# A change to a kernel

A Trainium2 kernel in Tile for eight cores. Each change is traced through the code before it is run; then its result is given, and at the end why.

## The inputs

From the reference program:

~~~python
kernel_name = 'mk_macaron_d1_jaxref_r8_b4f904'
~~~

The reference program's inputs, by name, type and shape, before any split over the cores:

~~~text
L0_attn_u: bfloat16 [8, 512, 128]
L0_attn_WA: bfloat16 [128, 128]
L0_attn_WB: bfloat16 [128, 128]
L0_attn_WAf: bfloat16 [128, 128]
L0_attn_WBf: bfloat16 [128, 128]
L0_attn_w1: bfloat16 [1, 128]
L0_attn_w2: bfloat16 [1, 128]
L0_attn_b: bfloat16 [1]
L0_attn_Wc: bfloat16 [1, 128]
L0_ffn_centroids: bfloat16 [64, 128]
L0_ffn_expert_biases: bfloat16 [64]
L0_ffn_Ws_up: bfloat16 [128, 64]
L0_ffn_Ws_down: bfloat16 [64, 128]
L0_ffn_W_up: bfloat16 [64, 128, 64]
L0_ffn_W_down: bfloat16 [64, 64, 128]
~~~

## The kernel

This version passes the check below. Lines that stand in the diff are not repeated here, as marked.

~~~python
import concourse.bass as bass
import concourse.tile as tile
from concourse import mybir
BF = mybir.dt.bfloat16
# ... lines 5 to 272 stand in the diff
~~~

## The check

Each version is built for the chip and then run in the instruction-level simulator with its race detector on. The run must end, and the outputs must be finite and agree with the reference within bounds. A version can fail by a data race, a semaphore race, a deadlock, NaN or inf, wrong values, a read of memory that it has not written, or a refusal by the build. The simulator fills memory that was never written with NaN and refuses most reads of bytes that still belong to an earlier tile. Tile gives a tile its slot at its first write; tiles of one tag take their slots in the order in which the code first writes them, while other ready work may be reordered; a deadlock over slots is found when the kernel is built. The race detector takes semaphore waits and drains, with what follows from them, as order. Queue order serves between TensorE's matmuls and transposes, except in the row-tile case below; on another engine it does not order a compute instruction's write after an earlier compute instruction's read, whatever the distance. It also counts as data races, when nothing orders them, two engines on one PSUM bank and 32-partition quadrant, reads included; two matmuls from different row tiles of one tiling mode into one bank and quadrant; and two Pool instructions in which different Q7 cores both read or both write the same 16 partitions, the cores being counted from each operand's start partition. A wait on an engine's compute instruction covers its earlier compute instructions. Most reads of SBUF or PSUM bytes last written under another tensor's name are refused, padding included.

## Change 1, to the kernel above

~~~diff
--- before.py
+++ after.py
@@ -5,268 +5,506 @@
 F32 = mybir.dt.float32
 ACT = mybir.ActivationFunctionType
 ALU = mybir.AluOpType
-NH = 2
-G = 6
+ET = mybir.EngineType
+G = 8
+POOL_UNITS = {10, 14, 20, 24, 28}
+SEQ1 = ((3, 0), (2, 0), (1, 0), (3, 1), (2, 1), (1, 1), (0, 0), (0, 1))
 def input_shard_spec():
     return {"L0_attn_u": (("core_a", "core_b", "hbm"), None, None)}
+class Sched:
+    def __init__(self, caps):
+        self.ops = []
+        self.caps = caps
+    def add(self, eng, dur, fn, deps=(), prio=0.0, acq=None, rel=(), name=""):
+        self.ops.append(dict(eng=eng, dur=dur, fn=fn, deps=[d for d in deps if d is not None], prio=prio,
+                             acq=acq, rel=rel, name=name))
+        return len(self.ops) - 1
+    def at(self, time):
+        return self.add(None, 0.0, None, prio=time)
+    def run(self):
+        ops = self.ops
+        n = len(ops)
+        fin = [None] * n
+        start = [None] * n
+        free = {}
+        slots = {r: [0.0] * k for r, k in self.caps.items()}
+        left = [len(o["deps"]) for o in ops]
+        users = [[] for _ in ops]
+        for i, o in enumerate(ops):
+            for d in o["deps"]:
+                users[d].append(i)
+        avail = set()
+        def lat(a, b):
+            if ops[a]["eng"] is None:
+                return 0.0
+            if ops[a]["eng"] == ops[b]["eng"]:
+                return 0.0 if ops[a]["eng"] == "PE" else 0.13
+            return 0.2
+        def done(i):
+            for u in users[i]:
+                left[u] -= 1
+                if left[u] == 0:
+                    avail.add(u)
+        for i, o in enumerate(ops):
+            if o["eng"] is None:
+                fin[i] = start[i] = o["prio"]
+        for i, o in enumerate(ops):
+            if o["eng"] is not None and left[i] == 0:
+                avail.add(i)
+        for i, o in enumerate(ops):
+            if o["eng"] is None:
+                done(i)
+        order = []
+        while avail:
+            best = None
+            per = {}
+            for i in avail:
+                o = ops[i]
+                r = max([fin[d] + lat(d, i) for d in o["deps"]], default=0.0)
+                if o["acq"]:
+                    s = slots[o["acq"]]
+                    if not s:
+                        continue
+                    r = max(r, min(s) + 0.2)
+                per.setdefault(o["eng"], []).append((max(r, free.get(o["eng"], 0.0)), o["prio"], i))
+            for e, c in per.items():
+                t0 = min(x[0] for x in c)
+                x = min((x for x in c if x[0] <= t0 + 0.02), key=lambda x: (x[1], x[2]))
+                if best is None or x[0] < best[0]:
+                    best = x
+            assert best is not None, "no op can be placed"
+            t, _, i = best
+            avail.remove(i)
+            o = ops[i]
+            start[i], fin[i] = t, t + o["dur"]
+            free[o["eng"]] = fin[i]
+            if o["acq"]:
+                s = slots[o["acq"]]
+                s.remove(min(s))
+            for r in o["rel"]:
+                slots[r].append(fin[i])
+            order.append(i)
+            done(i)
+        assert len(order) == sum(o["eng"] is not None for o in ops), "unplaced ops"
+        self.start, self.fin = start, fin
+        return order
+def program(nc, tc, ins, out, S, T):
+    cp, wp, hp, zp, yp, mp = T
+    def misc(shape, dtype, name):
+        return mp.tile(shape, dtype, tag="misc", name=name)
+    u_in = ins["L0_attn_u"]
+    t = {}
+    for nm, shape, dt in (
+        ("x_sb", [128, 4, 128], BF), ("wu", [128, 64, 64], BF), ("wd", [128, 2, 16, 128], BF),
+        ("wd2", [128, 32, 128], BF), ("wsu", [128, 64], BF), ("cent", [64, 128], BF), ("ebias", [1, 64], BF),
+        ("wsd", [128, 2, 128], BF), ("wb", [128, 2, 128], BF), ("wcol", [128, 2], BF), ("bcol", [128, 1], BF),
+        ("ident", [128, 130], BF), ("mhalf", [128, 4], F32), ("ones1", [1, 128], BF), ("edge", [128, 2, 128], BF),
+        ("uT", [128, 514], BF), ("centT", [128, 2, 64], BF), ("wext", [128, 2, 130], BF), ("d1", [128, 130], BF),
+        ("id2", [128, 130], BF), ("bh", [128, 1], F32), ("xnT1", [128, 4, 128], BF), ("xnT2", [128, 4, 128], BF),
+        ("gate1", [128, 2, 4, 128], BF), ("gate2", [128, 4, 128], BF), ("x1", [128, 4, 128], F32),
+        ("x2", [128, 4, 128], F32), ("xn0", [128, 4, 128], BF), ("st0", [128, 4, 6], F32), ("mv0", [128, 4, 2], F32),
+        ("rs0", [128, 4], F32), ("ve0", [128, 4], F32), ("th1", [128, 4, 64], F32), ("top1", [128, 4, 8], F32),
+        ("m1", [128, 4, 64], F32), ("sm1", [128, 4], F32), ("ri1", [128, 4], F32), ("cw1", [128, 4, 64, 4], BF),
+    ):
+        t[nm] = cp.tile(shape, dt, name=nm)
+    every = [cp.tile([128, 8, 128], BF, name=f"every{c}") for c in range(4)]
+    idn = t["ident"][:, 0:128]
+    wu_f = t["wu"][:].rearrange("d e f -> d (e f)")
+    wu_src = ins["L0_ffn_W_up"][:, :, :].rearrange("e d f -> d e f")
+    wd_src = ins["L0_ffn_W_down"][:, :, :].rearrange("(s e) (j k) d -> (e j) s k d", s=2, j=4)
+    wd2_src = ins["L0_ffn_W_down"][:, :, :].rearrange("e (j k) d -> (e j) k d", j=2)
+    nc.gpsimd.memset(t["wsd"][:], 0.0)
+    nc.sync.dma_start(out=t["x_sb"][:], in_=u_in[0].rearrange("(c p) d -> p c d", p=128))
+    nc.scalar.dma_start(out=t["cent"][:], in_=ins["L0_ffn_centroids"][:, :])
+    nc.sync.dma_start(out=t["wu"][:, 0:32], in_=wu_src[:, 0:32])
+    nc.scalar.dma_start(out=t["ebias"][:], in_=ins["L0_ffn_expert_biases"][:].unsqueeze(0))
+    nc.scalar.dma_start(out=t["wsu"][:], in_=ins["L0_ffn_Ws_up"][:, :])
+    nc.scalar.preload_act_table(ACT.Silu)
+    for q in range(2):
+        nc.sync.dma_start(out=t["wsd"][q * 64:(q + 1) * 64, q], in_=ins["L0_ffn_Ws_down"][:, :])
+    nc.sync.dma_start(out=t["wd"][:, 0], in_=wd_src[:, 0])
+    nc.sync.dma_start(out=t["wu"][:, 32:64], in_=wu_src[:, 32:64])
+    nc.sync.dma_start(out=t["wd"][:, 1], in_=wd_src[:, 1])
+    nc.sync.dma_start(out=t["wb"][:, 0], in_=ins["L0_attn_WB"][:, :])
+    nc.sync.dma_start(out=t["wb"][:, 1], in_=ins["L0_attn_WBf"][:, :])
+    nc.sync.dma_start(out=t["wcol"][:, 0:1], in_=ins["L0_attn_w1"][:, :].rearrange("a d -> d a"))
+    nc.sync.dma_start(out=t["wcol"][:, 1:2], in_=ins["L0_attn_w2"][:, :].rearrange("a d -> d a"))
+    nc.sync.dma_start(out=t["bcol"][:], in_=ins["L0_attn_b"][:].unsqueeze(0).to_broadcast([128, 1]))
+    for q in range(2):
+        nc.sync.dma_start(out=t["wd2"][:, q * 16:(q + 1) * 16], in_=wd2_src[:, q * 16:(q + 1) * 16])
+    a_x, a_cent, a_wsu, a_wu0, a_wd0, a_wu1, a_wd1, a_wb, a_wd2 = (
+        S.at(v) for v in (2.4, 3.0, 5.6, 5.5, 7.3, 10.2, 11.8, 13.5, 17.0))
+    A = S.add
+    def c_ident():
+        nc.gpsimd.memset(t["ident"][:], 1.0)
+        nc.gpsimd.affine_select(out=idn, in_=idn, compare_op=ALU.is_equal, fill=0.0, base=0, pattern=[[-1, 128]],
+                                channel_multiplier=1)
+        nc.gpsimd.memset(t["mhalf"][:], -0.5)
+        nc.gpsimd.memset(t["ones1"][:], 1.0)
+    o_id = A("POOL", 0.8, c_ident, prio=-10)
+    def c_zero():
+        nc.gpsimd.memset(t["edge"][:], 0.0)
+        nc.gpsimd.memset(t["uT"][:, 512:514], 0.0)
+    o_zero = A("POOL", 0.4, c_zero, [a_wu0], prio=30)
+    def f_bn(c):
+        return lambda: nc.vector.bn_stats(out=t["st0"][:, c], in_=t["x_sb"][:, c])
+    def f_ag(c):
+        return lambda: nc.vector.bn_aggr(out=t["mv0"][:, c], in_=t["st0"][:, c])
+    o = [A("DVE", 0.2, f_bn(c), [a_x], prio=-9) for c in range(4)]
+    o = [A("DVE", 0.075, f_ag(c), [o[c]], prio=-8) for c in range(4)]
+    def f_rs():
+        nc.gpsimd.tensor_scalar_add(t["ve0"][:], t["mv0"][:, :, 1], 1e-5)
+        nc.gpsimd.tensor_tensor(out=t["rs0"][:], in0=t["ve0"][:], in1=t["mhalf"][:], op=ALU.pow)
+    o_rs = A("POOL", 0.85, f_rs, o + [o_id], prio=-8)
+    def f_xn(c):
+        return lambda: nc.vector.tensor_scalar(
+            out=t["xn0"][:, c], in0=t["x_sb"][:, c], scalar1=t["mv0"][:, c, 0:1], scalar2=t["rs0"][:, c:c + 1],
+            op0=ALU.subtract, op1=ALU.mult)
+    o_xn = [A("DVE", 0.223, f_xn(c), [o_rs], prio=-7) for c in (3, 2, 1, 0)]
+    b = {}
+    def f_pc():
+        b["pc"] = misc([128, 64], BF, "pc")
+        nc.tensor.transpose(b["pc"][:], t["cent"][:], t["ident"][0:64, 0:64])
+    def f_centT():
+        nc.vector.tensor_copy(out=t["centT"][:], in_=b["pc"][:].unsqueeze(1).to_broadcast([128, 2, 64]))
+    o_pc = A("PE", 0.1, f_pc, [a_cent, o_id], prio=-9, acq="misc")
+    o_centT = A("DVE", 0.2, f_centT, [o_pc], prio=-8, rel=("misc",))
+    def f_pt0():
+        b["pt0"] = misc([128, 4, 128], BF, "pt0")
+        for c in (3, 2, 1, 0):
+            nc.tensor.transpose(b["pt0"][:, c], t["xn0"][:, c], idn)
+    o_pt0 = A("PE", 0.5, f_pt0, o_xn, prio=-7, acq="misc")
+    o_xT = A("ACT", 0.48, lambda: nc.scalar.copy(t["xnT1"][:], b["pt0"][:]), [o_pt0], prio=-7, rel=("misc",))
+    units = [("sh", 1, ((3, 2), (1, 0)))]
+    for c, s in SEQ1:
+        for g in range(2):
+            units.append(("g", 1, c, s, g))
+    for c in (3, 2, 1, 0):
+        for g in range(4):
+            if g == 2 and c in (3, 1):
+                units.append(("sh", 2, ((c, c - 1),)))
+            units.append(("g", 2, c, 0, g))
+    NU = len(units)
+    xT_op = {(1, c): o_xT for c in range(4)}
+    gate_op = {}
+    zt, ht, yt = {}, {}, {}
+    def u_prio(i):
+        return 5.0 + 0.92 * i
+    def r_pa():
+        b["pa"] = misc([128, 4, 2, 64], F32, "pa1")
+        for c in range(4):
+            nc.tensor.matmul(b["pa"][:, c], t["xnT1"][:, c], t["centT"][:], start=(c == 0), stop=False,
+                             skip_group_check=True)
+            nc.tensor.matmul(b["pa"][:, c, 1], t["ones1"][:], t["ebias"][:], start=False, stop=True,
+                             skip_group_check=True)
+    o_pa = A("PE", 0.8, r_pa, [o_xT, o_centT, a_wsu], prio=-6, acq="misc")
+    o_th = A("ACT", 0.27, lambda: nc.scalar.activation(t["th1"][:], b["pa"][:, :, 0], ACT.Tanh, scale=0.5), [o_pa],
+             prio=-6)
+    def r_max(c):
+        return lambda: nc.vector.max(out=t["top1"][:, c], in_=b["pa"][:, c, 1])
+    o_mx = [A("DVE", 0.131, r_max(c), [o_pa], prio=-6) for c in range(4)]
+    o_sg = A("POOL", 0.6, lambda: nc.gpsimd.tensor_scalar_add(t["th1"][:], t["th1"][:], 1.0), [o_th], prio=-6)
+    def r_sel(c):
+        return lambda: nc.vector.scalar_tensor_tensor(
+            out=t["m1"][:, c], in0=b["pa"][:, c, 1], scalar=t["top1"][:, c, 7:8], in1=t["th1"][:, c],
+            op0=ALU.is_ge, op1=ALU.mult, accum_out=t["sm1"][:, c:c + 1])
+    o_sel = [A("DVE", 0.196, r_sel(c), [o_mx[c], o_sg], prio=-5, rel=("misc",) if c == 3 else ()) for c in range(4)]
+    def r_ri():
+        nc.vector.tensor_scalar_add(t["sm1"][:], t["sm1"][:], 2e-8)
+        nc.vector.reciprocal(t["ri1"][:], t["sm1"][:])
+    o_ri = A("DVE", 0.3, r_ri, o_sel, prio=-5)
+    def r_cw(c):
+        return lambda: nc.vector.tensor_scalar_mul(
+            t["cw1"][:, c], t["m1"][:, c].unsqueeze(2).to_broadcast([128, 64, 4]), t["ri1"][:, c:c + 1])
+    o_cw = [A("DVE", 0.263, r_cw(c), [o_ri], prio=-5) for c in (3, 2, 1, 0)]
+    for s in range(2):
+        def r_pg(s=s):
+            b[f"pg{s}"] = misc([128, 4, 128], F32, f"pg1{s}")
+            for c in range(4):
+                nc.tensor.matmul(b[f"pg{s}"][:, c], t["cw1"][:, c, s * 32:(s + 1) * 32].rearrange("p e j -> p (e j)"),
+                                 idn, start=True, stop=True, skip_group_check=True)
+        def r_gt(s=s):
+            nc.vector.tensor_copy(out=t["gate1"][:, s], in_=b[f"pg{s}"][:])
+        o_pg = A("PE", 0.3, r_pg, o_cw, prio=-4 + s, acq="misc")
+        gate_op[1, s] = A("DVE", 0.6, r_gt, [o_pg], prio=-4 + s, rel=("misc",))
+    def w_pw():
+        b["pw"] = misc([128, 2, 128], BF, "pw")
+        for q in range(2):
+            nc.tensor.transpose(b["pw"][:, q], t["wb"][:, q], idn)
+    def w_ext():
+        nc.vector.tensor_sub(out=t["wext"][:, 0, 0:128], in0=b["pw"][:, 0], in1=idn)
+        nc.vector.tensor_copy(out=t["wext"][:, 1, 0:128], in_=b["pw"][:, 1])
+    def w_pv():
+        b["pv"] = misc([128, 2], F32, "pv")
+        for q in range(2):
+            nc.tensor.matmul(b["pv"][:, q:q + 1], t["wb"][:, q], t["wcol"][:, q:q + 1], start=True, stop=True)
+    def w_fin():
+        nc.gpsimd.tensor_scalar_mul(t["bh"][:], t["bcol"][:], 0.5)
+        nc.gpsimd.tensor_copy(out=t["id2"][:, 0:128], in_=idn)
+        nc.gpsimd.tensor_copy(out=t["id2"][:, 128:129], in_=t["wcol"][:, 1:2])
+        nc.gpsimd.tensor_scalar_mul(t["d1"][:, 0:128], t["wext"][:, 0, 0:128], -1.0)
+        nc.gpsimd.tensor_sub(out=t["d1"][:, 128:129], in0=t["wcol"][:, 0:1], in1=t["wext"][:, 0, 128:129])
+    o_pw = A("PE", 0.15, w_pw, [a_wb, o_id], prio=9, acq="misc")
+    o_we = A("DVE", 0.33, w_ext, [o_pw], prio=9, rel=("misc",))
+    o_pv = A("PE", 0.1, w_pv, [a_wb, o_we], prio=9, acq="misc")
+    o_wv = A("DVE", 0.07, lambda: nc.vector.tensor_copy(out=t["wext"][:, :, 128], in_=b["pv"][:]), [o_pv], prio=9,
+             rel=("misc",))
+    o_wf = A("POOL", 1.2, w_fin, [o_wv, o_zero], prio=12)
+    up_op, silu_op, gt_op, dn_op = {}, {}, {}, {}
+    y_state = {1: False, 2: False}
+    def mk_up(i):
+        un = units[i]
+        def fn():
+            z = zp.tile([128, G, 128], F32, tag="z", name=f"z{i}")
+            zt[i] = z
+            xt = t[f"xnT{un[1]}"]
+            if un[0] == "sh":
+                for n, pair in enumerate(un[2]):
+                    for q, c in enumerate(pair):
+                        nc.tensor.matmul(z[q * 64:(q + 1) * 64, n], t["wsu"][:], xt[:, c], start=True, stop=True,
+                                         skip_group_check=True)
+            else:
+                _, f, c, s, g = un
+                for j in range(G):
+                    if f == 1:
+                        o = s * 2048 + g * G + j
+                        w = wu_f[:, o:o + 2033:16]
+                    else:
+                        o = g * G + j
+                        w = wu_f[:, o:o + 4065:32]
+                    nc.tensor.matmul(z[:, j], w, xt[:, c], start=True, stop=True, skip_group_check=True)
+        return fn
+    def mk_silu(i):
+        un = units[i]
+        def fn():
+            h = hp.tile([128, G, 128], BF, tag="h", name=f"h{i}")
+            ht[i] = h
+            n = len(un[2]) if un[0] == "sh" else G
+            nc.scalar.activation(h[:, 0:n], zt.pop(i)[:, 0:n], ACT.Silu)
+        return fn
+    def mk_gate(i):
+        _, f, c, s, g = units[i]
+        gt = t["gate1"][:, s, c] if f == 1 else t["gate2"][:, c]
+        eng = nc.gpsimd if i in POOL_UNITS else nc.vector
+        def fn():
+            eng.tensor_tensor(out=ht[i][:], in0=ht[i][:], in1=gt.unsqueeze(1).to_broadcast([128, G, 128]),
+                              op=ALU.mult)
+        return fn
+    def mk_down(i, half):
+        un = units[i]
+        f = un[1]
+        def fn():
+            if not y_state[f]:
+                yt[f] = yp.tile([128, 4, 128], F32, tag="y", name=f"y{f}")
+            y, h = yt[f], ht[i]
+            if un[0] == "sh":
+                for n, pair in enumerate(un[2]):
+                    for q, c in enumerate(pair):
+                        nc.tensor.matmul(y[:, c], h[:, n], t["wsd"][:, q], start=not y_state[f], stop=False,
+                                         skip_group_check=True)
+                        y_state[f] = True
+            else:
+                _, _, c, s, g = un
+                for j in range(half * 4, half * 4 + 4):
+                    w = t["wd"][:, s, g * G + j] if f == 1 else t["wd2"][:, g * G + j]
+                    nc.tensor.matmul(y[:, c], h[:, j], w, start=not y_state[f], stop=False, skip_group_check=True)
+                    y_state[f] = True
+        return fn
+    def add_unit(i):
+        un = units[i]
+        f = un[1]
+        p = u_prio(i)
+        if un[0] == "sh":
+            cs = [c for pair in un[2] for c in pair]
+            dur, sd = 0.06 * len(cs), 0.05 + 0.107 * len(un[2])
+            deps = [xT_op[f, c] for c in cs] + [a_wsu]
+        else:
+            _, _, c, s, g = un
+            dur, sd = 0.45, 0.903
+            deps = [xT_op[f, c], a_wu0 if f == 1 and s == 0 else a_wu1]
+        if i:
+            deps.append(up_op[i - 1])
+        up_op[i] = A("PE", dur, mk_up(i), deps, prio=p - 2, acq="z", name=f"up{i}")
+        silu_op[i] = A("ACT", sd, mk_silu(i), [up_op[i]], prio=p, acq="h", rel=("z",), name=f"silu{i}")
+        ydep = list(x1_ops.values()) if f == 2 else []
+        if un[0] == "sh":
+            dn_op[i] = [A("PE", dur, mk_down(i, 0), [silu_op[i], a_wd0] + ydep, prio=p + 1, rel=("h",),
+                          name=f"dn{i}")]
+        else:
+            gk = (1, s) if f == 1 else (2, c)
+            pl = i in POOL_UNITS
+            gt_op[i] = A("POOL" if pl else "DVE", 2.05 if pl else 0.602, mk_gate(i), [silu_op[i], gate_op[gk]],
+                         prio=p + 1, name=f"gt{i}")
+            wdep = (a_wd0 if s == 0 else a_wd1) if f == 1 else a_wd2
+            d0 = A("PE", 0.225, mk_down(i, 0), [gt_op[i], wdep] + ydep, prio=p + 1, name=f"dn{i}")
+            d1 = A("PE", 0.225, mk_down(i, 1), [d0], prio=p + 1, rel=("h",), name=f"dn{i}b")
+            dn_op[i] = [d0, d1]
+    def unit_deps(f, c):
+        r = []
+        for i, un in enumerate(units):
+            if un[1] == f and i in dn_op and (un[0] == "sh" and any(c in q for q in un[2]) or
+                                              un[0] == "g" and un[2] == c):
+                r += dn_op[i]
+        return r
+    x1_ops = {}
+    edge_op = {}
+    uT_op = {}
+    def layernorm(xin, name, dep, p):
+        w = {}
+        def bn():
+            w["st"] = wp.tile([128, 6], F32, tag="st", name="st" + name)
+            w["mv"] = wp.tile([128, 2], F32, tag="mv", name="mv" + name)
+            nc.vector.bn_stats(out=w["st"][:], in_=xin)
+        def rs():
+            w["rs"] = wp.tile([128, 3], F32, tag="rs", name="rs" + name)
+            nc.gpsimd.tensor_scalar_add(w["rs"][:, 0:1], w["mv"][:, 1:2], 1e-5)
+            nc.gpsimd.tensor_tensor(out=w["rs"][:, 1:2], in0=w["rs"][:, 0:1], in1=t["mhalf"][:, 0:1], op=ALU.pow)
+            nc.gpsimd.tensor_scalar(out=w["rs"][:, 2:3], in0=w["mv"][:, 0:1], scalar1=w["rs"][:, 1:2], scalar2=-1.0,
+                                    op0=ALU.mult, op1=ALU.mult)
+        def xn():
+            w["xn"] = wp.tile([128, 128], BF, tag="xn", name="xn" + name)
+            nc.gpsimd.tensor_scalar(out=w["xn"][:], in0=xin, scalar1=w["rs"][:, 1:2], scalar2=w["rs"][:, 2:3],
+                                    op0=ALU.mult, op1=ALU.add)
+        o1 = A("DVE", 0.2, bn, [dep], prio=p)
+        o2 = A("DVE", 0.08, lambda: nc.vector.bn_aggr(out=w["mv"][:], in_=w["st"][:]), [o1], prio=p)
+        o3 = A("POOL", 1.15, rs, [o2], prio=p)
+        o4 = A("POOL", 0.42, xn, [o3], prio=p)
+        return w, o4
+    def mid(c, p):
+        bb = c * 128
+        w = {}
+        def f_x1():
+            nc.vector.scalar_tensor_tensor(out=t["x1"][:, c], in0=yt[1][:, c], scalar=0.5, in1=t["x_sb"][:, c],
+                                           op0=ALU.mult, op1=ALU.add)
+        x1_ops[c] = A("DVE", 0.2, f_x1, unit_deps(1, c), prio=p, name=f"x1_{c}")
+        ln, o_n = layernorm(t["x1"][:, c], f"a{c}", x1_ops[c], p)
+        def f_xu():
+            w["xu"] = wp.tile([128, 128], F32, tag="xu", name=f"xu{c}")
+            nc.gpsimd.tensor_add(out=w["xu"][:], in0=t["x1"][:, c], in1=ln["xn"][:])
+        o_xu = A("POOL", 0.4, f_xu, [o_n], prio=p + 3)
+        def f_pt():
+            w["pt"] = misc([128, 128], BF, f"pta{c}")
+            nc.tensor.transpose(w["pt"][:], ln["xn"][:], idn)
+        o_pt = A("PE", 0.06, f_pt, [o_n], prio=p, acq="misc")
+        uT_op[c] = A("ACT", 0.16, lambda: nc.scalar.copy(t["uT"][:, bb:bb + 128], w["pt"][:]), [o_pt], prio=p,
+                     rel=("misc",))
+        deps = [uT_op[c], o_wf]
+        if c < 3:
+            deps.append(uT_op[c + 1])
+        if c == 3:
+            deps.append(A("POOL", 0.13, lambda: nc.gpsimd.tensor_copy(out=t["edge"][:, 1, 127:128],
+                                                                      in_=t["uT"][:, 511:512]), [uT_op[3], o_zero],
+                          prio=p))
+        if c == 0:
+            deps.append(A("POOL", 0.13, lambda: nc.gpsimd.tensor_copy(out=t["edge"][:, 0, 0:1], in_=t["uT"][:, 0:1]),
+                          [uT_op[0], o_zero], prio=p))
+        def f_ps():
+            w["ps"] = misc([128, 130], F32, f"ps{c}")
+            mm = [(t["uT"][:, bb:bb + 128], t["wext"][:, 0, 0:129]),
+                  (t["uT"][:, bb + 1:bb + 129], t["wext"][:, 1, 0:129])]
+            if c == 0:
+                mm.append((t["edge"][:, 0], t["d1"][:, 0:129]))
+            if c == 3:
+                mm.append((t["edge"][:, 1], t["id2"][:, 0:129]))
+            for i, (l, r) in enumerate(mm):
+                nc.tensor.matmul(w["ps"][:, 0:129], l, r, start=(i == 0), stop=(i == len(mm) - 1),
+                                 skip_group_check=True)
+        o_ps = A("PE", 0.15, f_ps, deps, prio=p, acq="misc")
+        def f_gm():
+            w["gm"] = wp.tile([128, 1], F32, tag="gm", name=f"gm{c}")
+            nc.scalar.activation(w["gm"][:], w["ps"][:, 128:129], ACT.Tanh, scale=0.5, bias=t["bh"][:])
+        o_gm = A("ACT", 0.23, f_gm, [o_ps], prio=p)
+        o_g2 = A("DVE", 0.07, lambda: nc.vector.tensor_scalar(out=w["gm"][:], in0=w["gm"][:], scalar1=0.5,
+                                                              scalar2=0.5, op0=ALU.mult, op1=ALU.add), [o_gm],
+                 prio=p)
+        def f_x2():
+            nc.vector.scalar_tensor_tensor(out=t["x2"][:, c], in0=w["ps"][:, 0:128], scalar=w["gm"][:],
+                                           in1=w["xu"][:], op0=ALU.mult, op1=ALU.add)
+        o_x2 = A("DVE", 0.26, f_x2, [o_g2, o_xu], prio=p, rel=("misc",))
+        ln2, o_n2 = layernorm(t["x2"][:, c], f"b{c}", o_x2, p)
+        def f_pt2():
+            w["pt"] = misc([128, 128], BF, f"ptb{c}")
+            nc.tensor.transpose(w["pt"][:], ln2["xn"][:], idn)
+        o_pt2 = A("PE", 0.06, f_pt2, [o_n2], prio=p, acq="misc")
+        o_xt = A("ACT", 0.16, lambda: nc.scalar.copy(t["xnT2"][:, c], w["pt"][:]), [o_pt2], prio=p, rel=("misc",))
+        xT_op[2, c] = o_xt
+        def f_pa():
+            w["pa"] = misc([128, 2, 64], F32, f"pa2{c}")
+            nc.tensor.matmul(w["pa"][:], t["xnT2"][:, c], t["centT"][:], start=True, stop=False,
+                             skip_group_check=True)
+            nc.tensor.matmul(w["pa"][:, 1], t["ones1"][:], t["ebias"][:], start=False, stop=True,
+                             skip_group_check=True)
+        o_pa = A("PE", 0.1, f_pa, [o_xt], prio=p, acq="misc")
+        def f_th():
+            w["th"] = wp.tile([128, 64], F32, tag="th", name=f"th2{c}")
+            nc.scalar.activation(w["th"][:], w["pa"][:, 0], ACT.Tanh, scale=0.5)
+        def f_top():
+            w["top"] = wp.tile([128, 8], F32, tag="top", name=f"top2{c}")
+            nc.vector.max(out=w["top"][:], in_=w["pa"][:, 1])
+        o_th = A("ACT", 0.16, f_th, [o_pa], prio=p)
+        o_mx = A("DVE", 0.131, f_top, [o_pa], prio=p)
+        o_sg = A("POOL", 0.25, lambda: nc.gpsimd.tensor_scalar_add(w["th"][:], w["th"][:], 1.0), [o_th], prio=p)
+        def f_sel():
+            w["m"] = wp.tile([128, 64], F32, tag="m", name=f"m2{c}")
+            w["sm"] = wp.tile([128, 2], F32, tag="sm", name=f"sm2{c}")
+            nc.vector.scalar_tensor_tensor(out=w["m"][:], in0=w["pa"][:, 1], scalar=w["top"][:, 7:8], in1=w["th"][:],
+                                           op0=ALU.is_ge, op1=ALU.mult, accum_out=w["sm"][:, 0:1])
+        o_sel = A("DVE", 0.196, f_sel, [o_sg, o_mx], prio=p, rel=("misc",))
+        o_a = A("DVE", 0.07, lambda: nc.vector.tensor_scalar_add(w["sm"][:, 0:1], w["sm"][:, 0:1], 2e-8), [o_sel],
+                prio=p)
+        o_r = A("DVE", 0.08, lambda: nc.vector.reciprocal(w["sm"][:, 1:2], w["sm"][:, 0:1]), [o_a], prio=p)
+        def f_cw():
+            w["cw"] = wp.tile([128, 64, 2], BF, tag="cw", name=f"cw2{c}")
+            nc.vector.tensor_scalar_mul(w["cw"][:], w["m"][:].unsqueeze(2).to_broadcast([128, 64, 2]),
+                                        w["sm"][:, 1:2])
+        o_cw = A("DVE", 0.2, f_cw, [o_r], prio=p)
+        def f_pg():
+            w["pg"] = misc([128, 128], F32, f"pg2{c}")
+            nc.tensor.matmul(w["pg"][:], w["cw"][:].rearrange("p e j -> p (e j)"), idn, start=True, stop=True,
+                             skip_group_check=True)
+        o_pg = A("PE", 0.06, f_pg, [o_cw], prio=p, acq="misc")
+        gate_op[2, c] = A("DVE", 0.2, lambda: nc.vector.tensor_copy(out=t["gate2"][:, c], in_=w["pg"][:]), [o_pg],
+                          prio=p, rel=("misc",))
+    cc_box = []
+    def finish(c):
+        w = {}
+        def f_ob():
+            w["ob"] = cp.tile([128, 128], BF, name=f"ob{c}")
+            nc.vector.scalar_tensor_tensor(out=w["ob"][:], in0=yt[2][:, c], scalar=0.5, in1=t["x2"][:, c],
+                                           op0=ALU.mult, op1=ALU.add)
+        def f_send():
+            cc = cc_box[0]
+            inc = cc.remote_dma_broadcast_einops(every[c][:], w["ob"][:], remote_sem=cc.sems[c],
+                                                 repeat="R p f -> S p R f")
+            cc.wait_inc(cc.sems[c], inc, acquire=[every[c][:]])
+            nc.sync.dma_start(out=out[:, c * 128:(c + 1) * 128, :].rearrange("r p d -> p r d"), in_=every[c][:])
+        o_ob = A("DVE", 0.2, f_ob, unit_deps(2, c), prio=0)
+        A("POOL", 0.2, f_send, [o_ob], prio=1)
+    n1 = sum(u[1] == 1 for u in units)
+    for i in range(n1):
+        add_unit(i)
+    for r, c in enumerate((3, 2, 1, 0)):
+        mid(c, r * 0.5)
+    for i in range(n1, NU):
+        add_unit(i)
+    for c in (3, 2, 1, 0):
+        finish(c)
+    return cc_box, every
 def kernel(tc, ins, outs):
     nc = tc.nc
-    out = outs[0]
-    pid = nc.sync.partition_id()
-    u_in = ins["L0_attn_u"]
     with (
         tc.tile_pool(name="const", bufs=1) as cp,
-        tc.tile_pool(name="work", bufs=2) as wp,
-        tc.tile_pool(name="hbuf", bufs=6) as hp,
-        tc.tile_pool(name="zps", bufs=2, space=bass.MemoryType.PSUM) as zp,
-        tc.tile_pool(name="mps", bufs=2, space=bass.MemoryType.PSUM) as mp,
+        tc.tile_pool(name="work", bufs=8) as wp,
+        tc.tile_pool(name="hbuf", bufs=12) as hp,
+        tc.tile_pool(name="zps", bufs=3, space=bass.MemoryType.PSUM) as zp,
+        tc.tile_pool(name="yps", bufs=1, space=bass.MemoryType.PSUM) as yp,
+        tc.tile_pool(name="mps", bufs=1, space=bass.MemoryType.PSUM) as mp,
+        tc.manual_schedule(engines={ET.PE, ET.Activation, ET.DVE, ET.Pool, ET.SP}),
     ):
-        nc.scalar.preload_act_table(ACT.Silu)
-        def misc(shape, dtype, name):
-            return mp.tile(shape, dtype, tag="misc", name=name)
-        x_sb = cp.tile([128, NH, 2, 128], BF, name="x_sb")
-        for h in (1, 0):
-            nc.sync.dma_start(
-                out=x_sb[:, h], in_=u_in[0, h * 256:(h + 1) * 256, :].rearrange("(p c) d -> p c d", c=2))
-        cent = cp.tile([64, 128], BF, name="cent")
-        nc.scalar.dma_start(out=cent[:], in_=ins["L0_ffn_centroids"][:, :])
-        ebias = cp.tile([1, 64], BF, name="ebias")
-        nc.scalar.dma_start(out=ebias[:], in_=ins["L0_ffn_expert_biases"][:].unsqueeze(0))
-        wsu = cp.tile([128, 64], BF, name="wsu")
-        nc.scalar.dma_start(out=wsu[:], in_=ins["L0_ffn_Ws_up"][:, :])
-        wu = cp.tile([128, 64, 64], BF, name="wu")
-        wu_src = ins["L0_ffn_W_up"][:, :, :].rearrange("e d f -> d e f")
-        for s in range(2):
-            nc.sync.dma_start(out=wu[:, s * 32:(s + 1) * 32, :], in_=wu_src[:, s * 32:(s + 1) * 32, :])
-        wsd = cp.tile([128, 2, 128], BF, name="wsd")
-        nc.gpsimd.memset(wsd[:], 0.0)
-        for q in range(2):
-            nc.scalar.dma_start(out=wsd[q * 64:(q + 1) * 64, q], in_=ins["L0_ffn_Ws_down"][:, :])
-        wd = cp.tile([128, 2, 16, 128], BF, name="wd")
-        wd_src = ins["L0_ffn_W_down"][:, :, :].rearrange("(s e) (j k) d -> (e j) s k d", s=2, j=4)
-        for s in range(2):
-            nc.scalar.dma_start(out=wd[:, s], in_=wd_src[:, s])
-        wb = cp.tile([128, 2, 128], BF, name="wb")
-        nc.sync.dma_start(out=wb[:, 0], in_=ins["L0_attn_WB"][:, :])
-        nc.sync.dma_start(out=wb[:, 1], in_=ins["L0_attn_WBf"][:, :])
-        wcol = cp.tile([128, 2], BF, name="wcol")
-        nc.sync.dma_start(out=wcol[:, 0:1], in_=ins["L0_attn_w1"][:, :].rearrange("a d -> d a"))
-        nc.sync.dma_start(out=wcol[:, 1:2], in_=ins["L0_attn_w2"][:, :].rearrange("a d -> d a"))
-        bcol = cp.tile([128, 1], BF, name="bcol")
-        nc.sync.dma_start(out=bcol[:], in_=ins["L0_attn_b"][:].unsqueeze(0).to_broadcast([128, 1]))
-        ident = cp.tile([128, 130], BF, name="ident")
-        nc.gpsimd.memset(ident[:], 1.0)
-        nc.gpsimd.affine_select(out=ident[:, 0:128], in_=ident[:, 0:128], compare_op=ALU.is_equal, fill=0.0,
-                                base=0, pattern=[[-1, 128]], channel_multiplier=1)
-        idn = ident[:, 0:128]
-        mhalf = cp.tile([128, 2], F32, name="mhalf")
-        nc.gpsimd.memset(mhalf[:], -0.5)
-        ones1 = cp.tile([1, 128], BF, name="ones1")
-        nc.gpsimd.memset(ones1[:], 1.0)
-        edge = cp.tile([128, 2, 128], BF, name="edge")
-        nc.gpsimd.memset(edge[:], 0.0)
-        uT = cp.tile([128, NH, 2, 130], BF, name="uT")
-        nc.gpsimd.memset(uT[:, 1, 0, 128:130], 0.0)
-        def layernorm(xin, name):
-            st = wp.tile([128, 2, 6], F32, tag="st", name="st" + name)
-            mv = wp.tile([128, 2, 2], F32, tag="mv", name="mv" + name)
-            for c in range(2):
-                nc.vector.bn_stats(out=st[:, c], in_=xin[:, c])
-            for c in range(2):
-                nc.vector.bn_aggr(out=mv[:, c], in_=st[:, c])
-            rs = wp.tile([128, 2], F32, tag="rs", name="rs" + name)
-            ve = wp.tile([128, 2], F32, tag="ve", name="ve" + name)
-            nc.gpsimd.tensor_scalar_add(ve[:], mv[:, :, 1], 1e-5)
-            nc.gpsimd.tensor_tensor(out=rs[:], in0=ve[:], in1=mhalf[:], op=ALU.pow)
-            xn = wp.tile([128, 2, 128], BF, tag="xn", name="xn" + name)
-            for c in range(2):
-                nc.vector.tensor_scalar(out=xn[:, c], in0=xin[:, c], scalar1=mv[:, c, 0:1], scalar2=rs[:, c:c + 1],
-                                        op0=ALU.subtract, op1=ALU.mult)
-            return xn
-        def transpose2(xn, name):
-            pt = misc([128, 2, 128], BF, "pt" + name)
-            for c in range(2):
-                nc.tensor.transpose(pt[:, c], xn[:, c], idn)
-            return pt
-        centT = cp.tile([128, 2, 64], BF, name="centT")
-        wext = cp.tile([128, 2, 130], BF, name="wext")
-        d1 = cp.tile([128, 130], BF, name="d1")
-        id2 = cp.tile([128, 130], BF, name="id2")
-        bh = cp.tile([128, 1], F32, name="bh")
-        def prep_cent():
-            pc = misc([128, 64], BF, "pc")
-            nc.tensor.transpose(pc[:], cent[:], ident[0:64, 0:64])
-            for q in range(2):
-                nc.vector.tensor_copy(out=centT[:, q], in_=pc[:])
-        def prep_attn():
-            nc.gpsimd.tensor_scalar_mul(bh[:], bcol[:], 0.5)
-            pw = misc([128, 2, 128], BF, "pw")
-            for q in range(2):
-                nc.tensor.transpose(pw[:, q], wb[:, q], idn)
-            for q in range(2):
-                nc.vector.tensor_copy(out=wext[:, q, 0:128], in_=pw[:, q])
-            pv = misc([128, 2], F32, "pv")
-            for q in range(2):
-                nc.tensor.matmul(pv[:, q:q + 1], wb[:, q], wcol[:, q:q + 1], start=True, stop=True)
-            nc.vector.tensor_copy(out=wext[:, :, 128], in_=pv[:])
-            nc.gpsimd.tensor_copy(out=id2[:, 0:128], in_=idn)
-            nc.gpsimd.tensor_copy(out=id2[:, 128:129], in_=wcol[:, 1:2])
-            nc.gpsimd.tensor_sub(out=d1[:, 0:128], in0=idn, in1=wext[:, 0, 0:128])
-            nc.gpsimd.tensor_sub(out=d1[:, 128:129], in0=wcol[:, 0:1], in1=wext[:, 0, 128:129])
-        def ffn_front(xin, name):
-            xn = layernorm(xin, name)
-            pt = transpose2(xn, name)
-            xnT = wp.tile([128, 2, 128], BF, tag="xnT", name="xnT" + name)
-            nc.vector.tensor_copy(out=xnT[:], in_=pt[:])
-            return xnT
-        def router(xnT, name):
-            pa = misc([128, 2, 2, 64], F32, "pa" + name)
-            for c in range(2):
-                nc.tensor.matmul(pa[:, c], xnT[:, c], centT[:], start=True, stop=False, skip_group_check=True)
-                nc.tensor.matmul(pa[:, c, 1], ones1[:], ebias[:], start=False, stop=True, skip_group_check=True)
-            top = wp.tile([128, 2, 8], F32, tag="top", name="top" + name)
-            for c in range(2):
-                nc.vector.max(out=top[:, c], in_=pa[:, c, 1])
-            th = wp.tile([128, 2, 64], F32, tag="th", name="th" + name)
-            nc.scalar.activation(th[:], pa[:, :, 0], ACT.Tanh, scale=0.5)
-            mk = wp.tile([128, 2, 64], F32, tag="mk", name="mk" + name)
-            nc.vector.tensor_tensor(out=mk[:], in0=pa[:, :, 1], in1=top[:, :, 7:8].to_broadcast([128, 2, 64]),
-                                    op=ALU.is_ge)
-            sg = wp.tile([128, 2, 64], F32, tag="sg", name="sg" + name)
-            nc.vector.scalar_tensor_tensor(out=sg[:], in0=th[:], scalar=1.0, in1=mk[:], op0=ALU.add, op1=ALU.mult)
-            sm = wp.tile([128, 2], F32, tag="sm", name="sm" + name)
-            nc.vector.reduce_sum(sm[:], sg[:], axis=mybir.AxisListType.X)
-            nc.vector.tensor_scalar_add(sm[:], sm[:], 2e-8)
-            ri = wp.tile([128, 2], F32, tag="ri", name="ri" + name)
-            nc.vector.reciprocal(ri[:], sm[:])
-            cw = wp.tile([128, 2, 64, 4], BF, tag="cw", name="cw" + name)
-            for c in range(2):
-                nc.vector.tensor_scalar_mul(cw[:, c], sg[:, c].unsqueeze(2).to_broadcast([128, 64, 4]),
-                                            ri[:, c:c + 1])
-            pg = misc([128, 2, 2, 128], F32, "pg" + name)
-            for s in range(2):
-                for c in range(2):
-                    nc.tensor.matmul(pg[:, s, c], cw[:, c, s * 32:(s + 1) * 32].rearrange("p e j -> p (e j)"),
-                                     idn, start=True, stop=True, skip_group_check=True)
-            gt = wp.tile([128, 2, 256], BF, tag="gt", name="gt" + name)
-            nc.vector.tensor_copy(out=gt[:], in_=pg[:].rearrange("p s c t -> p s (c t)"))
-            return gt
-        wu_f = wu[:].rearrange("d e f -> d (e f)")
-        def ffn_main(xnT, name):
-            xr = xnT[:].rearrange("p c t -> p (c t)")
-            tiles = [(s, k) for s in range(2) for k in range(16)]
-            groups = [tiles[i:i + G] for i in range(0, 32, G)]
-            y = misc([128, 2, 128], F32, "y" + name)
-            gt = None
-            first = True
-            for gi, grp in enumerate(groups):
-                last = gi == len(groups) - 1
-                z = zp.tile([128, G, 256], F32, tag="z", name=f"z{name}{gi}")
-                hg = hp.tile([128, G, 256], BF, tag="h", name=f"h{name}{gi}")
-                n = len(grp)
-                for i, (s, k) in enumerate(grp):
-                    b = s * 2048 + k
-                    nc.tensor.matmul(z[:, i], wu_f[:, b:b + 2033:16], xr, start=True, stop=True,
-                                     skip_group_check=True)
-                if last:
-                    for c in range(2):
-                        nc.tensor.matmul(z[c * 64:(c + 1) * 64, n, 0:128], wsu[:], xnT[:, c], start=True, stop=True,
-                                         skip_group_check=True)
-                    w = n * 256 + 128
-                else:
-                    w = n * 256
-                zf = z[:].rearrange("p a b -> p (a b)")
-                hf = hg[:].rearrange("p a b -> p (a b)")
-                nc.scalar.activation(hf[:, 0:w], zf[:, 0:w], ACT.Silu)
-                if gi == 0:
-                    gt = router(xnT, name)
-                i = 0
-                while i < n:
-                    s = grp[i][0]
-                    j = i
-                    while j < n and grp[j][0] == s:
-                        j += 1
-                    nc.vector.tensor_tensor(out=hg[:, i:j], in0=hg[:, i:j],
-                                            in1=gt[:, s].unsqueeze(1).to_broadcast([128, j - i, 256]), op=ALU.mult)
-                    i = j
-                for i, (s, k) in enumerate(grp):
-                    for c in range(2):
-                        nc.tensor.matmul(y[:, c], hg[:, i, c * 128:(c + 1) * 128], wd[:, s, k],
-                                         start=first, stop=False, skip_group_check=True)
-                        first = False
-                if last:
-                    for c in range(2):
-                        nc.tensor.matmul(y[:, c], hg[:, n, 0:128], wsd[:, c],
-                                         start=False, stop=True, skip_group_check=True)
-            return y
-        def attn(h, x1):
-            xn = layernorm(x1, f"a{h}")
-            pt = transpose2(xn, f"a{h}")
-            nc.vector.tensor_copy(out=uT[:, h, :, 0:128], in_=pt[:])
-            if h == 1:
-                nc.gpsimd.tensor_copy(out=edge[:, 1, 127:128], in_=uT[:, 1, 1, 127:128])
-            else:
-                nc.gpsimd.tensor_copy(out=edge[:, 0, 0:1], in_=uT[:, 0, 0, 0:1])
-                nc.gpsimd.tensor_copy(out=uT[:, 0, 0, 128:129], in_=uT[:, 1, 0, 0:1])
-            xu = wp.tile([128, 2, 128], F32, tag="xu", name=f"xu{h}")
-            nc.gpsimd.tensor_add(out=xu[:], in0=x1[:], in1=xn[:])
-            ps = misc([128, 2, 130], F32, f"ps{h}")
-            first = True
-            for c in range(2):
-                nxt = uT[:, h, 1, 0:128] if c == 0 else uT[:, h, 0, 1:129]
-                mm = [(uT[:, h, c, 0:128], wext[:, 0, 0:129]), (nxt, wext[:, 1, 0:129])]
-                if h == 0 and c == 0:
-                    mm.append((edge[:, 0], d1[:, 0:129]))
-                if h == 1 and c == 1:
-                    mm.append((edge[:, 1], id2[:, 0:129]))
-                for i, (l, r) in enumerate(mm):
-                    nc.tensor.matmul(ps[:, c, 0:129], l, r, start=first, stop=(i == len(mm) - 1),
-                                     skip_group_check=True)
-                    first = False
-            gm = wp.tile([128, 2], F32, tag="gm", name=f"gm{h}")
-            nc.scalar.activation(gm[:], ps[:, :, 128], ACT.Tanh, scale=0.5, bias=bh[:])
-            nc.vector.tensor_scalar(out=gm[:], in0=gm[:], scalar1=0.5, scalar2=0.5, op0=ALU.mult, op1=ALU.add)
-            df = wp.tile([128, 2, 128], F32, tag="df", name=f"df{h}")
-            nc.vector.tensor_sub(out=df[:], in0=ps[:, :, 0:128], in1=xn[:])
-            x2 = wp.tile([128, 2, 128], F32, tag="x2", name=f"x2{h}")
-            for c in range(2):
-                nc.vector.scalar_tensor_tensor(out=x2[:, c], in0=df[:, c], scalar=gm[:, c:c + 1], in1=xu[:, c],
-                                               op0=ALU.mult, op1=ALU.add)
-            return x2
-        order = (1, 0)
-        xnT = {}
-        prep_cent()
-        for h in order:
-            xnT[h] = ffn_front(x_sb[:, h], f"f{h}")
-        y1 = {}
-        x2 = {}
-        xnT2 = {}
-        y1[1] = ffn_main(xnT[1], "m1")
-        prep_attn()
-        def mid(h):
-            x1 = wp.tile([128, 2, 128], F32, tag="x1", name=f"x1{h}")
-            nc.vector.scalar_tensor_tensor(out=x1[:], in0=y1[h][:], scalar=0.5, in1=x_sb[:, h],
-                                           op0=ALU.mult, op1=ALU.add)
-            x2[h] = attn(h, x1)
-            xnT2[h] = ffn_front(x2[h], f"g{h}")
-        with tc.high_priority():
-            mid(1)
-        y1[0] = ffn_main(xnT[0], "m0")
-        with tc.high_priority():
-            mid(0)
-        every = {h: cp.tile([128, 8, 256], BF, name=f"every{h}") for h in order}
-        def finish(h, y2):
-            ob = cp.tile([128, 256], BF, name=f"ob{h}")
-            nc.vector.scalar_tensor_tensor(out=ob[:].rearrange("p (c d) -> p c d", c=2), in0=y2[:], scalar=0.5,
-                                           in1=x2[h][:], op0=ALU.mult, op1=ALU.add)
-            with tc.collective(replica_groups=[list(range(8))], shared_outs=[every[h][:]], sems=1) as cc:
-                inc = cc.remote_dma_broadcast_einops(every[h][:], ob[:], remote_sem=cc.sems[0],
-                                                     repeat="R p f -> S p R f")
-                cc.wait_inc(cc.sems[0], inc, acquire=[every[h][:]])
-            nc.sync.dma_start(
-                out=out[:, h * 256:(h + 1) * 256, :].rearrange("r (p c) d -> p r (c d)", c=2),
-                in_=every[h][:])
-        ya = ffn_main(xnT2[1], "n1")
-        finish(1, ya)
-        yb = ffn_main(xnT2[0], "n0")
-        finish(0, yb)
+        S = Sched({"z": 3, "misc": 1, "h": 12})
+        cc_box, every = program(nc, tc, ins, outs[0], S, (cp, wp, hp, zp, yp, mp))
+        order = S.run()
+        with tc.collective(replica_groups=[list(range(8))], shared_outs=[e[:] for e in every], sems=4) as cc:
+            cc_box.append(cc)
+            for i in order:
+                S.ops[i]["fn"]()
~~~

### Trace

1. Hunks in order.
 - Constants: G 6→8, `POOL_UNITS`, `SEQ1`.
 - `Sched`: a build-time list scheduler with slot counts for z, misc and h.
 - `program` head: tiles in `t`, `every` ×4, reordered DMAs, new `wd2`, `uT` [128,514].
 - Layernorm, router and gates over all four chunks; `wext[0]` now holds W minus identity.
 - Units: up, silu, gate and down as separate ops; `y` [128,4,128] in pool `yps`.
 - `mid` per chunk: attention, second layernorm, second router.
 - `finish`: four sends on `cc.sems[c]`.
 - `kernel`: new pool sizes, `manual_schedule`, one collective with `sems=4`.

2. PSUM space. z is 8·128·4 = 4096 bytes, two banks, times 3 = 6. y is 2048 bytes, one bank. The largest misc is `pa1`, 4·2·64·4 = 2048, one bank. The total is 8 of 8 banks, so it fits exactly. Each matmul stays inside a bank: z[:, j] is 512 bytes and 4 of them fill a bank. SBUF: h takes 12·2 KiB, wu, wd and wd2 8 KiB each, `every` 8 KiB, and the rest is small; far below 208 KiB.

3. Can a slot order hang? The functions are emitted in `order`, and an op enters it only when `left[u] == 0` and, for `acq`, when `slots[...]` is non-empty. A slot returns in `for r in o["rel"]: slots[r].append(fin[i])`, when the releasing op is placed. Every acquire is therefore emitted after an earlier tenant's last listed reader. One misc case needs care: `o_sel` releases only at c == 3, while c = 0, 1, 2 also read `pa`. All four wait for `o_sg`; `o_mx` goes 0..3 at equal priority and ties go to the lower index, so sel3 is placed last. For h, `d1` or the single shared down releases, after both halves. Work tags with 8 slots hold at most 8 tiles (`st`, `mv`, `rs`, `xn`: a0–a3, b0–b3). No cycle is found there.

4. Could `assert best is not None` fire? The misc holders need only DVE, ACT or POOL ops that acquire no misc: ps waits for `o_g2` and `o_xu`, pa2 for `o_sg` and `o_mx`. The up chain `deps.append(up_op[i - 1])` places all 17 first-FFN ups before the second's, and their silus have lower priority values. A block would need 12 h tiles held by second-FFN units while a first-FFN silu is unplaced; chunk 3's second-FFN ups wait through a long `mid` chain, so that is implausible.

5. Unit indices. Unit 0 is shared and 1–16 are first-FFN groups. Chunk 3: 17, 18, shared 19, 20, 21. Chunk 2: 22–25. Chunk 1: 26, 27, shared 28, 29, 30. Chunk 0: 31–34. `POOL_UNITS` contains 28, a shared unit. Does that call a gate with the wrong shape? The set is consulted only in `mk_gate` and the group branch, so 28 is inert. Units 10, 14, 20 and 24 gate on Pool with SBUF operands only.

6. Weight indices. For f = 1 row r of z is column s·2048+16r+k, which is expert r//4, j = r%4, matching `(e j) s k d` with k = g·8+j. For f = 2 it is 32r+k, expert r//2, matching `wd2` with j=2; the last, k = 31, ends at 31+4065 = 4096. The gate for f = 2 repeats each expert twice (`[128, 64, 2]`). All agree.

7. Accumulation in y. `start=not y_state[f]` is evaluated at emission, so only the first emitted matmul clears the bank; other columns then find clear bits and overwrite, as the Trainium skill describes for one first_mm per bank and quadrant. No later matmul to y has start. Is the absence of any `stop=True` harmful? The skill says last_mm has no observable effect on hardware and that hardware permits a synchronised read of a partial sum; that speaks for the chip only, and every y matmul here also carries `skip_group_check=True`. `r_pa` uses start only at c = 0, and the bias matmul adds onto set bits.

8. y1 to y2 in one slot. `ydep = list(x1_ops.values())` places every second-FFN down after all four x1 reads, and each x1 has `unit_deps(1, c)`. While x1_3 reads y1, PE may still write other columns of that bank; Tile's same-bank tracking orders those engines. The same closes the th and max readers of pa, and `f_ob`.

9. Reads before writes. `o_ps` depends on `uT_op[c]`, `uT_op[c+1]`, `o_wf` and, at the ends, the edge copies. Chunk 3 reads column 512, zeroed by `o_zero`, reached through `o_wf`. `uT[:, bb+1:bb+129]` for c=0 takes column 128 from chunk 1. d1, id2 and wext are read over 0:129 only, all written. A shared unit with pair (3,2) depends on both xT ops. z of a shared unit is written at partitions 0:64 and 64:128, different quadrants, and silu reads only `0:n`. `w["pt"]` is rebound, but only after the uT copy was emitted.

10. Attention algebra. wext[0] is WB transposed minus I, so ps already contains minus u, replacing the removed `df`. d1 = −wext[0] leaves the first token with next·WBf, as before after subtraction; id2 cancels −I... more exactly, at the last token it adds u, as the old code did. The gate column is formed as before. The layernorm's `rs[:, 2:3]` is −mean·rstd, so x·rstd plus it is right.

11. Router: `scalar_tensor_tensor` masks (1+tanh) and sums through `accum_out`, replacing `reduce_sum`; the F32 sum is then offset by 2e-8 and inverted. The Trainium skill does not state this instruction's accumulator operator; a sum is what the use needs.

12. Collective. Each chunk has its own `cc.sems[c]` and `every[c]`, so no increment can satisfy another chunk's wait. The send precedes its `wait_inc`, in the same order on all cores, so cores do not block one another. The sync store reads `every[c]` after `acquire=[every[c][:]]` in emission order.

13. Weighing. No step leads to a failure. The riskiest new access is DVE reading y1 while PE accumulates neighbouring columns of its bank; the same-bank tracking closes it, with `unit_deps` and `ydep` for values and slot. Residual doubts are the unseen manual-schedule behaviour and the accumulator. The forecast is a pass.

Verdict before the run: it passes the check (chance of passing: 77 in 100).

### Result

The version passed the check.

## Why change 1 passed

A near version deadlocked:

~~~text
concourse.bass_interp.DeadlockException: Deadlock detected!
Tile pta2_655 (needed by I-656, InstMatmult from kernel.py::387) is waiting for a slot of tag 'misc' of pool 'mps' (bufs=1); all of that tag's slots are held by ps3_625.
Tile xna1_641 (needed by I-642, InstTensorScalarPtr from kernel.py::366) is waiting for a slot of tag 'xn' of pool 'work' (bufs=2); all of that tag's slots are held by xna2_620, xna3_589.
If the tiles on a line above must be live at the same time, raise bufs= for their tag or give some of them another tag.
[cut]
~~~

From that version to this one:

~~~diff
--- before.py
+++ after.py
@@ -495,5 +495,5 @@
     with (
         tc.tile_pool(name="const", bufs=1) as cp,
-        tc.tile_pool(name="work", bufs=2) as wp,
+        tc.tile_pool(name="work", bufs=8) as wp,
         tc.tile_pool(name="hbuf", bufs=12) as hp,
         tc.tile_pool(name="zps", bufs=3, space=bass.MemoryType.PSUM) as zp,
~~~

The easiest place to break was slot use in the "work" pool. `Sched({"z": 3, "misc": 1, "h": 12})` models three tags. It does not model `xn`, `xu` or the other work tags, so its order takes no account of them.

The line that keeps it right is `tc.tile_pool(name="work", bufs=8)`. The tags `st`, `mv`, `rs` and `xn` have eight tiles each (a0 to a3, b0 to b3), and `xu`, `gm`, `th`, `top`, `m`, `sm` and `cw` have four each. No work tile ever waits for a slot.

The near version differs only in `bufs=2`. Its message says xna1 waits for a slot held by xna2 and xna3, and pta2 waits for the misc slot held by ps3. The likely link, not named in the printed part, is `f_xu`. It is placed with `prio=p + 3`, so the third xn write can stand ahead of chunk 3's xu on Pool. That xu must read xna3, and `f_x2` needs it before releasing ps3. pta2, which would free part of xna2's use, waits on ps3 in turn.

The rule comes from the message and the check's text: a tile gets its slot at its first write, and tiles of one tag take theirs in written order.

On a chip. No chip run of this version is shown, and a pass in the simulator leaves that open.

The trace in hindsight. Step 3 decided it: "Work tags with 8 slots hold at most 8 tiles" closes what the near run shows. The recount agrees: four chunks times two layernorms give 8, and the remaining work tags need 4. It did not notice that the delayed `f_xu` makes this count matter, and step 13 named the y1 read as riskiest instead. Step 4's "implausible" was a guess; the pass shows `assert best is not None` did not fire. The result also settles, for the check, step 11's doubt about the operator behind `accum_out` and step 13's doubt about the manual schedule.

To carry over. When a kernel's order is fixed by its own scheduler, list the pool tags that scheduler does not model, and compare each tag's tile count with `bufs=`; where tiles exceed slots, check whether a delayed reader stands behind the next first write on the same engine.
